# A change to a kernel

A Trainium2 kernel in raw Bass. Each change is traced through the code before it is run; then its result is given, and at the end why.

## The inputs

From the reference program:

~~~python
kernel_name = 'mk_adaln_d1_jaxref_r8_f4a0f6'
~~~

The reference program's inputs, by name, type and shape:

~~~text
L0_attn_x: float32 [2, 1024, 256]
L0_attn_Wq: float32 [256, 2048]
L0_attn_bq: float32 [2048]
L0_attn_Wk: float32 [256, 2048]
L0_attn_bk: float32 [2048]
L0_attn_Wv: float32 [256, 2048]
L0_attn_bv: float32 [2048]
L0_attn_Wo: float32 [2048, 256]
L0_attn_bo: float32 [256]
L0_ffn_wq_gate: int32 [704, 256]
L0_ffn_s_gate: float32 [704]
L0_ffn_wq_up: int32 [704, 256]
L0_ffn_s_up: float32 [704]
L0_ffn_wq_down: int32 [256, 704]
L0_ffn_s_down: float32 [256]
L0_c: float32 [2, 256]
L0_wmod: float32 [256, 1536]
~~~

## The kernel

This version passes the check below. Parts that the changes do not touch are left out, as marked.

~~~python
from contextlib import ExitStack
import numpy as np
import concourse.bass as bass
from concourse import mybir
F32 = mybir.dt.float32
F32R = mybir.dt.float32r
BF16 = mybir.dt.bfloat16
I32 = mybir.dt.int32
ALU = mybir.AluOpType
ACT = mybir.ActivationFunctionType
AX = mybir.AxisListType.X
P = 128
BATCH, SEQ, DIM = 2, 1024, 256
HEADS, DH = 16, 128
INNER = HEADS * DH
HID = 704
TOK = BATCH * SEQ
KT = DIM // P
NQ = SEQ // P
NTT = TOK // P
CH = 512
NCH = TOK // CH
HM = (HID + P - 1) // P
HLAST = HID - (HM - 1) * P
PAIRS = HEADS // 2
UNITS = 2 * BATCH
TILES = UNITS * NQ
EPS = 1e-5
SCALE = DH ** -0.5
WHOLE = 256.0
ZERO_POINT = 128.0
MASKED = -3.0e38
COL_BQ, COL_BK, COL_BV = 0, HEADS, 2 * HEADS
COL_C = 3 * HEADS
COL_SG = COL_C + BATCH * KT
COL_SU = COL_SG + HM
COL_SD = COL_SU + HM
NCOLS = COL_SD + KT
SROWS = NCOLS - COL_SG
MOD_SA, MOD_CA, MOD_SB, MOD_CB, MOD_GA, MOD_GB = (KT * j for j in range(6))
LATE_PAIRS = [(which, p) for p in range(HM // 2) for which in range(2)]
DOWN_PAIRS = HM // 2
GU = 8
GU_F32 = 4
MOMENTS_AT = {8: 3}
NEWTON_AT = {9: 3}
NORMAL_AT = {6: 2, 11: 3}
TURN_AT = {7: (4,), 8: (5,), 12: (6,), 13: (7,)}
RESIDUAL_AT = {0: ((2, 0), (2, 1)), 6: ((3, 0), (3, 1))}
LOW_AT = {0: 2, 1: 3, 8: 4, 9: 5, 13: 6, 14: 7}
PAUSE_AT = {2: 2, 9: 3}
OUT_TILES = [(2 * n, 2) for n in range(NTT // 2 - 2)] + [(n, 1) for n in range(NTT - 4, NTT)]
ORDER = [0, 7, 1, 6, 2, 5, 3, 4]
P_AT = [0, 1, 9, 11, 0, 3, 9, 13]
P_BLOCKS = 18
T_GROUPS = [(t + 4) // 4 for t in ORDER]
T_FIRST = [sum(T_GROUPS[:s]) for s in range(NQ)]
T_UNIT = sum(T_GROUPS)
ALL_UNITS = PAIRS * UNITS
WQ, WK, WV, WO = range(4)
TENSOR_PLAN = """make:K0+ make:Q0+ scores:0 turn:6.0- turn:7.0- scores:1 scores:2 turn:7.1- make:P0- turn:0.0
        make:P1- scores:3 turn:1.0 make:W00- make:K1+ scores:4 turn:1.1 make:W01- turn:2.0 make:Q1+
        make:W10- scores:5 turn:3.0 make:W11- turn:3.1 make:V0 turn:4.0 scores:6 make:V1 turn:5.0 scores:7
        turn:5.1"""
SCALAR_PLAN = """out:K0+ exp:7- turn:6.0- exp:0 split:V out:Q0+ turn:7.0- turn:7.1- high:P0- turn:0.0 exp:1 exp:2
        high:P1- high:K0+ high:Q0+ turn:1.0 out:K1+ turn:1.1 split:K exp:3 turn:2.0 exp:4 out:Q1+ turn:3.0
        split:Q exp:5 turn:3.1 turn:4.0 high:V0 high:K1+ high:V1 turn:5.0 exp:6 split:O turn:5.1 high:Q1+"""
VECTOR_PLAN = """max:0 turn:6.0- turn:7.0- turn:7.1- max:1 low:P0- add:K0+ max:2 turn:0.0 add:Q0+ low:P1- max:3
        sum:W00- turn:1.0 max:4 sum:W01- turn:1.1 turn:2.0 sum:W10- max:5 turn:3.0 sum:W11- add:K1+ turn:3.1
        turn:4.0 max:6 low:V0 add:Q1+ low:V1 max:7 turn:5.0 turn:5.1"""
POOL_PLAN = """rotate:K0+ split:V rotate:Q0+ low:K0+ low:Q0+ rotate:K1+ split:K rotate:Q1+ split:Q low:K1+ low:Q1+
        split:O"""
PLANS_30 = {
    TENSOR_PLAN: """make:K0+ make:Q0+ scores:0 turn:6.0- turn:7.0- scores:1 scores:2 turn:7.1- make:P0- turn:0.0
        make:P1- scores:3 turn:1.0 make:W00- make:K1+ scores:4 turn:1.1 make:W01- turn:2.0 make:Q1+
        make:W10- scores:5 turn:3.0 make:W11- make:L0 turn:3.1 make:L1 turn:4.0 scores:6 make:L2 make:L3 turn:5.0 scores:7
        make:L4 turn:5.1 make:L5""",
    SCALAR_PLAN: """out:K0+ exp:7- turn:6.0- exp:0 out:Q0+ turn:7.0- turn:7.1- float:3 high:P0- turn:0.0 exp:1 exp:2
        high:P1- high:K0+ high:Q0+ turn:1.0 out:K1+ turn:1.1 exp:3 turn:2.0 exp:4 out:Q1+ turn:3.0
        exp:5 turn:3.1 out:L0 turn:4.0 out:L1 high:K1+ out:L2 turn:5.0 out:L3 exp:6 turn:5.1 out:L4 high:Q1+ out:L5""",
    VECTOR_PLAN: """largest:0 max:0 turn:6.0- turn:7.0- turn:7.1- max:1 low:P0- add:K0+ max:2 turn:0.0 add:Q0+ largest:1
        low:P1- max:3 sum:W00- turn:1.0 max:4 sum:W01- turn:1.1 turn:2.0 sum:W10- max:5 turn:3.0 sum:W11- add:K1+ turn:3.1
        turn:4.0 max:6 largest:2 add:Q1+ max:7 turn:5.0 turn:5.1"""}
PLANS_31 = {
    TENSOR_PLAN: """make:K0+ make:Q0+ scores:0 turn:6.0- turn:7.0- scores:1 scores:2 turn:7.1- make:P0- turn:0.0
        make:P1- scores:3 turn:1.0 make:W00- make:X scores:4 turn:1.1 turn:2.0 make:W01- scores:5 make:D0 turn:3.0
        make:W10- turn:3.1 turn:4.0 make:W11- scores:6 make:D1 turn:5.0 scores:7 make:D2 turn:5.1""",
    SCALAR_PLAN: """out:K0+ exp:7- turn:6.0- exp:0 out:Q0+ turn:7.0- turn:7.1- high:P0- turn:0.0 exp:1 exp:2
        high:P1- turn:1.0 turn:1.1 exp:3 turn:2.0 exp:4 out:D0 turn:3.0
        exp:5 turn:3.1 turn:4.0 out:D1 exp:6 turn:5.0 out:D2 turn:5.1""",
    VECTOR_PLAN: """largest:3 max:0 turn:6.0- turn:7.0- turn:7.1- max:1 low:P0- max:2 turn:0.0 moments:0
        low:P1- max:3 sum:W00- turn:1.0 width:X max:4 turn:1.1 turn:2.0 sum:W01- max:5 turn:3.0 sum:W10- turn:3.1 turn:4.0
        sum:W11- max:6 max:7 turn:5.0 turn:5.1"""}
ENDING = {
    TENSOR_PLAN: """turn:6.0- turn:7.0- turn:7.1- make:P0- make:H0 make:H1 make:P1- ffn:0 make:W00- make:W01- make:H2 ffn:1
        make:W10- make:W11- make:H3 ffn:2 ffn:3 ffn:4 ffn:5""",
    SCALAR_PLAN: """exp:7- turn:6.0- turn:7.0- turn:7.1- normal:0 normal:1 normal:2 normal:3 high:P0- out:H0 out:H1
        normal:4 normal:5 normal:6 normal:7 high:P1- tanh:0 out:H2 tanh:1 gu:0 out:H3 tanh:2 gu:1 tanh:3 gu:2 tanh:4 gu:3
        tanh:5 gu:4""",
    VECTOR_PLAN: """newton:0 turn:6.0- turn:7.0- turn:7.1- moments:1 low:P0- newton:1 low:P1- ffn:0 sum:W00- sum:W01- ffn:1
        sum:W10- sum:W11- ffn:2 ffn:3 moments:2 ffn:4 newton:2 ffn:5"""}
UNIT_29 = {SCALAR_PLAN: """out:K0+ exp:7- turn:6.0- exp:0 out:Q0+ turn:7.0- turn:7.1- high:P0- turn:0.0 exp:1 float:0 exp:2
        high:P1- high:K0+ high:Q0+ turn:1.0 float:1 out:K1+ turn:1.1 exp:3 turn:2.0 exp:4 out:Q1+ float:2 turn:3.0
        exp:5 turn:3.1 turn:4.0 high:V0 high:K1+ high:V1 turn:5.0 exp:6 turn:5.1 high:Q1+"""}
def unit_plan(plan, u):
    out = []
    last = {ALL_UNITS - 3: UNIT_29, ALL_UNITS - 2: PLANS_30, ALL_UNITS - 1: PLANS_31, ALL_UNITS: ENDING}
    plan = last.get(u, {}).get(plan, plan)
    for token in plan.split():
        what, name = token.rstrip("+-").split(":")
        v = u + {"+": 1, "-": -1}.get(token[-1], 0)
        if what == "split":
            which = "QKVO".index(name)
            n = v // UNITS + (which != WO)
            if v % UNITS == (0 if which == WO else 2) and n < PAIRS and v < ALL_UNITS:
                out.append((what, which, n))
        elif name[0] in "LDHX":
            out.append((what, v, ({"L": "late", "D": "down", "H": "h", "X": "width"}[name[0]], int(name[1:] or 0))))
        elif what in ("float", "largest", "moments", "newton", "normal", "ffn", "tanh", "gu"):
            out.append((what, v, (int(name),)))
        elif name[0] in "KQ":
            if 1 <= v < ALL_UNITS:
                out.append((what, v, ("qk", v, int(name[0] == "K"), int(name[1]))))
            elif v == ALL_UNITS and what in ("make", "out") and name[1] == "0":
                out.append((what, v, ("gate", "KQ".index(name[0]))))
        elif name[0] == "V":
            piece = ("v", 2 * (v // UNITS) + 1 + v % UNITS // 2, v % 2 * 2 + int(name[1]))
            if v >= 0 and piece[1] < 2 * PAIRS:
                out.append((what, v, piece))
        elif v == -1 and name[0] == "P":
            out.append((what, v, ("v", 0, 2 + int(name[1]))))
        elif 0 <= v < ALL_UNITS:
            if name[0] == "P":
                out.append((what, v, ("pv", v, int(name[1]))))
            elif name[0] == "W":
                out.append((what, v, ("wo", v, int(name[1]), int(name[2]))))
            else:
                out.append((what, v, tuple(int(x) for x in name.split("."))))
    return out
FIRST_QK = [("qk", 0, 1, 0), ("qk", 0, 0, 0), ("qk", 0, 1, 1), ("qk", 0, 0, 1)]
FIRST_V = [("v", 0, 0), ("v", 0, 1)]
BEFORE_LOOP = FIRST_QK + FIRST_V + [piece for what, _, piece in unit_plan(TENSOR_PLAN, 0) if what == "make"]
PIECES = FIRST_QK + FIRST_V + [piece for u in range(ALL_UNITS + 1) for what, _, piece in unit_plan(TENSOR_PLAN, u)
                               if what == "make"]
PIECE_AT = {piece: n for n, piece in enumerate(PIECES)}
RANK = {piece: sum(other[0] == piece[0] for other in PIECES[:n]) for piece, n in PIECE_AT.items()}
PER_PASS = {"qk": 4 * UNITS, "v": 2 * UNITS, "pv": 2 * UNITS, "wo": 4 * UNITS, "gate": 0, "late": 0, "down": 0, "h": 0, "width": 0}
PIECES_PER_PASS = sum(PER_PASS.values())
class Span:
    def __init__(self, first, last, i=None):
        self.i = i
        self.units = range(first, last) if i is None else range(first + UNITS, last + UNITS)
    def work(self, plan):
        return [x for u in self.units for x in unit_plan(plan, u)]
    def count(self, n, per_round):
        return n if self.i is None else self.i * per_round + (n - per_round)
    def pieces(self, piece):
        return self.count(PIECE_AT[piece] + 1, PIECES_PER_PASS)
    def rank(self, piece, more=0):
        return self.count(RANK[piece] + more, PER_PASS[piece[0]])
    def bank(self, piece):
        return PIECE_AT[piece] % 2
    def before(self, piece):
        n = PIECE_AT[piece]
        return PIECES[n - 2] if n >= 2 else None
    def tiles(self, u, step):
        return self.count(u * NQ + step, TILES)
    def passes(self, n):
        return self.count(n, 1)
    def groups(self, u, step, more=0):
        return self.count(u * T_UNIT + T_FIRST[step] + more, UNITS * T_UNIT)
def unit_batch(u):
    return u // 2 % BATCH
def build(nc, x, wq, bq, wk, bk, wv, bv, wo, bo, wq_gate, s_gate, wq_up, s_up, wq_down, s_down, c, wmod,
          cos, sin, out):
    with ExitStack() as ctx:
        def sem(name):
            return ctx.enter_context(nc.semaphore(name))
        base = (nc.sbuf_base + 31) // 32 * 32
        KB = 1024
        A_HTH, A_HTL, A_Y = 0, 16 * KB, 32 * KB
        A_QK, A_V, A_PT = 48 * KB, 80 * KB, 112 * KB
        A_W, A_ROPE, A_RAW, A_P, A_SMALL = 148 * KB, 172 * KB, 188 * KB, 194 * KB, 194 * KB + 512 * P_BLOCKS
        A_WO, A_O = A_W + 12 * KB, A_W + 16 * KB
        small_at = [A_SMALL]
        def at(name, offset, shape, dt):
            return nc.alloc_sbuf_tensor_at(name, shape, dt, offset=base + offset)
        def small(name, shape, dt):
            size = int(np.prod(shape[1:])) * (2 if dt == BF16 else 4)
            t = at(name, small_at[0], shape, dt)
            small_at[0] += (size + 31) // 32 * 32
            return t
        hT_hi = at("hT_hi", A_HTH, [P, KT, TOK], F32R)
        hT_lo = at("hT_lo", A_HTL, [P, KT, TOK], F32R)
        y = at("y", A_Y, [P, NTT, DIM], F32)
        qk_hi = at("qk_hi", A_QK, [P, 2, 2, SEQ], F32R)
        qk_lo = at("qk_lo", A_QK + 16 * KB, [P, 2, 2, SEQ], F32R)
        v_hi = at("v_hi", A_V, [P, BATCH, NQ, 2 * DH], F32R)
        v_lo = at("v_lo", A_V + 16 * KB, [P, BATCH, NQ, 2 * DH], F32R)
        pT_hi = at("pT_hi", A_PT, [P, NQ + 1, CH], F32R)
        pT_lo = at("pT_lo", A_PT + 18 * KB, [P, NQ + 1, CH], F32R)
        w_hi = at("w_hi", A_W, [P, 3, KT, 2 * DH], F32R)
        w_lo = at("w_lo", A_W + 6 * KB, [P, 3, KT, 2 * DH], F32R)
        wo_hi = at("wo_hi", A_WO, [P, 2, DIM], F32R)
        wo_lo = at("wo_lo", A_WO + 2 * KB, [P, 2, DIM], F32R)
        o_hi = at("o_hi", A_O, [P, 2, CH], F32R)
        o_lo = at("o_lo", A_O + 4 * KB, [P, 2, CH], F32R)
        cos_sb = at("cos_sb", A_ROPE, [P, SEQ], F32)
        sin_sb = at("sin_sb", A_ROPE + 4 * KB, [P, SEQ], F32)
        straight = at("straight", A_ROPE + 8 * KB, [P, 2, CH], F32)
        swapped = at("swapped", A_ROPE + 12 * KB, [P, 2, CH], F32)
        w_raw = at("w_raw", A_RAW, [P, 3, KT, 2 * DH], F32)
        wo_raw = at("wo_raw", A_RAW + 4 * KB, [P, 2, DIM], F32)
        probs = at("probs", A_P, [P, P_BLOCKS * P], F32)
        ident = small("ident", [P, P], F32)
        mask_wide = small("mask_wide", [P, SEQ], BF16)
        cols = small("cols", [P, NCOLS], F32)
        bq_s = small("bq_s", [P, HEADS], F32)
        tanh_c = small("tanh_c", [P, BATCH * KT], F32)
        silu_c = small("silu_c", [P, BATCH * KT], F32)
        mod = small("mod", [P, 6 * KT, BATCH], F32)
        sign = small("sign", [P, 2 * KT, BATCH], F32)
        magnitude = small("magnitude", [P, 2 * KT, BATCH], F32)
        bn = small("bn", [P, NTT, 6], F32)
        mv = small("mv", [P, NTT, 2], F32)
        var = small("var", [P, NTT], F32)
        root = small("root", [P, NTT], F32)
        rstd = small("rstd", [P, NTT], F32)
        newton = small("newton", [P, NTT], F32)
        neg_max = small("neg_max", [P, NQ], F32)
        row_sum = small("row_sum", [P, 2, NQ], F32)
        inv_sum = small("inv_sum", [P, 2, NQ], F32)
        assert base + small_at[0] <= nc.sbuf_usable_end, (base + small_at[0], nc.sbuf_usable_end)
        x_in = at("x_in", A_QK, [P, NTT, DIM], F32)
        wmod_a = at("wmod_a", A_QK + 24 * KB, [P, KT, 4, DIM], F32)
        xn = at("xn", A_PT, [P, NTT, DIM], F32)
        h32 = at("h32", A_PT + 28 * KB, [P, 4, CH], F32)
        wmod_g = at("wmod_g", A_V + 8 * KB, [P, KT, 2, DIM], F32)
        wo_all = at("wo_all", A_Y, [P, HEADS, DIM], F32)
        straight_b = at("straight_b", A_V + 24 * KB, [P, 2, CH], F32)
        swapped_b = at("swapped_b", A_V + 28 * KB, [P, 2, CH], F32)
        b_rows = at("b_rows", A_P, [3 * HEADS, P], F32)
        c_rows = at("c_rows", A_P + 512, [BATCH * KT, P], F32)
        s_rows = at("s_rows", A_P + 1024, [SROWS, P], F32)
        bo_wide = at("bo_wide", A_P + 1536, [P, DIM], F32)
        x2 = at("x2", A_QK, [P, NTT, DIM], F32)
        int_main = [at("int_gate", A_HTH, [P, 4, DIM], I32), at("int_up", A_HTH + 8 * KB, [P, 4, DIM], I32)]
        f_main = [at("f_gate", A_HTH, [P, 4, DIM], F32), at("f_up", A_HTH + 8 * KB, [P, 4, DIM], F32)]
        int_rest = at("int_rest", A_HTL, [P, 2, HM - 4, DIM], I32)
        f_rest = at("f_rest", A_HTL, [P, 2, HM - 4, DIM], F32)
        int_down = at("int_down", A_RAW, [P, KT, HID], I32)
        f_down = at("f_down", A_RAW, [P, KT, HID], F32)
        wg_hi = [at("gate_hi", A_ROPE, [P, KT, HID], F32R), at("up_hi", A_ROPE + 5632, [P, KT, HID], F32R)]
        wg_full = [at("gate_full", A_V, [P, KT, HID], F32), at("up_full", A_V + 16 * KB, [P, KT, HID], F32)]
        wd_hi = at("wd_hi", A_W, [P, HM, DIM], F32R)
        wd_full = at("wd_full", A_QK + 16 * KB, [P, HM, DIM], F32)
        h2_32 = [at("h2_32a", A_HTH + 4 * KB, [P, 2, CH], F32), at("h2_32b", A_HTH + 12 * KB, [P, 2, CH], F32),
                 at("h2_32c", A_V + 8 * KB, [P, 2, CH], F32), at("h2_32d", A_V + 12 * KB, [P, 2, CH], F32)]
        g_row = [at("ga_row", A_V + 22 * KB, [P, BATCH, DIM], F32), at("gb_row", A_QK + 22 * KB, [P, BATCH, DIM], F32)]
        xn2 = [at("xn2_0", A_HTL + 4 * KB, [P, 4, DIM], F32), at("xn2_1", A_HTL + 12 * KB, [P, 4, DIM], F32),
               at("xn2_2", A_V + 24 * KB, [P, 4, DIM], F32), at("xn2_3", A_V + 28 * KB, [P, 4, DIM], F32)]
        gu = [at("gu_a", A_ROPE + 11 * KB, [P, 2, CH], F32), at("gu_b", A_PT + 32 * KB, [P, 2, CH], F32)]
        gu_hi = at("gu_hi", A_PT, [P, GU, CH], F32R)
        gu_lo = at("gu_lo", A_PT + 2 * KB * GU, [P, GU, CH], F32R)
        tanh_g = at("tanh_g", A_P, [P, 2, CH], F32)
        silu_g = at("silu_g", A_P + 4 * KB, [P, 2, CH], F32)
        half_sgu = small("half_sgu", [P, HM], F32)
        half_sg = small("half_sg", [P, HM], F32)
        guess = small("guess", [P, NTT], I32)
        shift_x2 = small("shift_x2", [P, NTT], F32)
        largest = small("largest", [P, 7], F32)
        largest_rest, largest_last = largest[:, 2:4], largest[:, 4:6]
        largest_of = small("largest_of", [P, 1], F32)
        largest_all = small("largest_all", [1, 1], F32)
        wide = small("wide", [1, 1], I32)
        assert base + small_at[0] <= nc.sbuf_usable_end, (base + small_at[0], nc.sbuf_usable_end)
        ps_s = ctx.enter_context(nc.psum_tensor("ps_s", [P, 2, SEQ], F32))
        ps_t = ctx.enter_context(nc.psum_tensor("ps_t", [P, 2, CH], F32))
        ps_r = ctx.enter_context(nc.psum_tensor("ps_r", [P, 2, CH], F32))
        zeroed = sem("zeroed")
        bq_ready = sem("bq_ready")
        consts_ready = sem("consts_ready")
        mask_ready = sem("mask_ready")
        c_ready = sem("c_ready")
        b_rows_ready = sem("b_rows_ready")
        s_rows_ready = sem("s_rows_ready")
        x_ready = [sem(f"x_ready{n}") for n in range(NCH)]
        wmod_a_ready = sem("wmod_a_ready")
        wmod_b_ready = sem("wmod_b_ready")
        tables_ready = sem("tables_ready")
        raw_ready = [sem(f"raw_{x}_ready") for x in ("wq", "wk", "wv", "wo")]
        wo_all_ready = sem("wo_all_ready")
        cols_turned = sem("cols_turned")
        cols_ready = sem("cols_ready")
        tanh_ready = sem("tanh_ready")
        silu_ready = sem("silu_ready")
        mod_made = sem("mod_made")
        mod_ready = sem("mod_ready")
# ... lines 299 to 377 left out
        def gu_at(n, size):
            return gu[n % GU_F32 // 2][0:size, n % 2, :]
# ... lines 380 to 391 left out
        def _(sp):
# ... lines 393 to 425 left out
            def run(ps):
                for u in ps.units:
                    n = u // UNITS + 1
                    qk = [piece for what, _, piece in unit_plan(TENSOR_PLAN, u) if what == "make" and piece[0] == "qk"]
# ... lines 430 to 483 left out
        def _(pool):
            pool.memset(s_rows[:, :], 0.0).then_inc(zeroed, 1)
            pool.memset(largest[:, :], 0.0).then_inc(largest_cleared, 1)
            pool.memset(ident[:, :], 0.0).then_inc(pool_chain, 1)
            pool.memset(mask_wide[:, :], 0.0).then_inc(pool_chain, 1)
            pool.wait_ge(pool_chain, 2)
            pool.affine_select(out=ident[:, :], in_=ident[:, :], compare_op=ALU.not_equal, fill=1.0, base=0,
# ... lines 491 to 517 left out
            def run(ps):
                for what, x, piece in ps.work(POOL_PLAN):
                    if what == "rotate":
                        rotate(ps, piece)
                    elif what == "low":
# ... lines 523 to 582 left out
        def _(act):
# ... lines 584 to 586 left out
            def qk_out(ps, piece):
# ... lines 588 to 595 left out
                nc.scalar.activation(rope_buffers(piece)[0][:, q, :], ps_r[:, ps.bank(piece), :], ACT.Identity, bias=bias,
                                     scale=SCALE if which == 0 else 1.0).then_inc(straight_ready, 1)
            def gate_out(ps, piece):
                act.wait_ge(piece_made, ps.pieces(piece))
                nc.scalar.activation(g_row[piece[1]][:, :, :],
                                     ps_r[:, ps.bank(piece), :].rearrange("p (b n) -> p b n", b=BATCH), ACT.Copy)\
# ... lines 602 to 607 left out
            def v_high(ps, piece):
                _, pb, j = piece
                act.wait_ge(piece_made, ps.pieces(piece))
                nc.scalar.activation(v_hi[:, pb % BATCH, 2 * j:2 * j + 2, :],
                                     ps_r[:, ps.bank(piece), :].rearrange("p (t n) -> p t n", t=2),
                                     ACT.Copy).then_inc(v_hi_ready, 1)
            def o_high(ps, piece):
                act.wait_ge(piece_made, ps.pieces(piece))
                nc.scalar.activation(o_hi[:, piece[2], :], ps_r[:, ps.bank(piece), :], ACT.Copy).then_inc(o_hi_ready, 1)
# ... lines 617 to 629 left out
            def h_out(n):
# ... lines 631 to 634 left out
                src, shift, gain = ps_t[:, n % 2, :], mod[:, k, b:b + 1], mod[:, KT + k, b:b + 1]
# ... lines 636 to 667 left out
            def turn_out(ps, u, step, j):
                k0, k1 = groups_of(ORDER[step])[j]
                act.wait_ge(turned, ps.groups(u, step, j + 1))
                nc.scalar.activation(
                    turned_at(ORDER[step], k0, k1)(pT_hi),
                    ps_t[:, (T_FIRST[step] + j) % 2, 0:(k1 - k0) * P].rearrange("p (k q) -> p k q", q=P),
                    ACT.Copy).then_inc(pT_hi_ready, 1)
            def exponentials(ps, u, step):
# ... lines 676 to 679 left out
                nc.scalar.activation(probs[:, P_AT[step] * P:(P_AT[step] + t + 1) * P], ps_s[:, step % 2, 0:(t + 1) * P],
# ... lines 681 to 692 left out
            def late_out(ps, piece):
                which, first, size = late_span(piece[1])
                act.wait_ge(piece_made, ps.pieces(piece))
                nc.scalar.activation(wg_full[which][:, :, first:first + size],
                                     ps_r[:, ps.bank(piece), 0:KT * size].rearrange("p (k h) -> p k h", k=KT), ACT.Copy)\
                    .then_inc(late_full, 1)
            def down_out(ps, piece):
                n, bank = piece[1], ps.bank(piece)
                act.wait_ge(piece_made, ps.pieces(piece))
                if n < DOWN_PAIRS - 1:
                    ins = nc.scalar.activation(wd_full[:, 2 * n:2 * n + 2, :],
                                               ps_r[:, bank, :].rearrange("p (m d) -> p m d", m=2), ACT.Copy)
                else:
                    nc.scalar.activation(wd_full[:, 2 * n, :], ps_r[:, bank, 0:DIM], ACT.Copy)
                    ins = nc.scalar.activation(wd_full[0:HLAST, 2 * n + 1, :], ps_r[0:HLAST, bank, DIM:2 * DIM], ACT.Copy)
                ins.then_inc(down_full, 1)
            def normal(t):
# ... lines 710 to 718 left out
            def h_piece_out(ps, piece):
                act.wait_ge(piece_made, ps.pieces(piece))
                h2_parts(piece[1], ps_r[:, ps.bank(piece), :])
            def h2_out(n):
                act.wait_ge(xn2_turned, n + 1 - GROUPS4 // 2)
                act.wait_ge(h2_ready, n - 3)
                h2_parts(n, ps_t[:, n % 2, :])
# ... lines 726 to 748 left out
            def do(ps, what, x, piece):
                if what == "exp":
                    exponentials(ps, x, *piece)
                elif what == "turn":
# ... lines 753 to 757 left out
                elif what == "normal":
                    normal(*piece)
                elif what == "tanh":
                    gate_tanh(*piece)
                elif what == "gu":
# ... lines 763 to 774 left out
            for n in range(HM, NCH * HM):
                gate_tanh(n)
                gu_high(n - 1)
                if n in NORMAL_AT:
                    for t in range(4):
                        normal(4 * NORMAL_AT[n] + t)
# ... lines 781 to 784 left out
        def _(dve):
# ... lines 786 to 791 left out
            def norm(src, dst, tiles, tile_ready, done):
                moments(src, tiles, tile_ready)
                reciprocal_roots(tiles)
                normalise(src, dst, tiles, done)
            def moments(src, tiles, tile_ready):
# ... lines 797 to 806 left out
            def reciprocal_roots(tiles):
# ... lines 808 to 811 left out
                link(nc.vector.tensor_tensor(newton[:, part], rstd[:, part], rstd[:, part], ALU.mult))
                link(nc.vector.tensor_tensor(newton[:, part], newton[:, part], var[:, part], ALU.mult))
                link(nc.vector.tensor_scalar(newton[:, part], newton[:, part], -0.5, 1.5, ALU.mult, ALU.add))
                link(nc.vector.tensor_tensor(rstd[:, part], rstd[:, part], newton[:, part], ALU.mult))
# ... lines 816 to 845 left out
            def v_low(ps, piece):
# ... lines 847 to 849 left out
                nc.vector.tensor_tensor(v_lo[part], ps_r[:, ps.bank(piece), :].rearrange("p (t n) -> p t n", t=2),
                                        v_hi[part].bitcast(F32), ALU.subtract).then_inc(v_ready, 1)
            def o_low(ps, piece):
                chunk = piece[2]
                dve.wait_ge(o_hi_ready, ps.rank(piece, 1))
                nc.vector.tensor_tensor(o_lo[:, chunk, :], ps_r[:, ps.bank(piece), :], o_hi[:, chunk, :].bitcast(F32),
# ... lines 856 to 904 left out
            def turn_low(ps, u, step, j):
# ... lines 906 to 908 left out
                nc.vector.tensor_tensor(
                    turned_at(t, k0, k1)(pT_lo),
                    ps_t[:, (T_FIRST[step] + j) % 2, 0:(k1 - k0) * P].rearrange("p (k q) -> p k q", q=P),
                    turned_at(t, k0, k1)(pT_hi).bitcast(F32), ALU.subtract).then_inc(pT_ready, 1)
            def wo_add(ps, piece):
# ... lines 914 to 919 left out
                for s in range(2):
                    t = 4 * chunk + 2 * j + s
                    tt = unit_batch(u) * NQ + t
                    ins = nc.vector.scalar_tensor_tensor(
                        y[:, tt, :], ps_r[:, ps.bank(piece), s * DIM:s * DIM + DIM], inv_sum[:, u % 2, t:t + 1],
# ... lines 925 to 937 left out
            def x2_roots(n):
# ... lines 939 to 942 left out
                for step in range(3):
                    link(nc.vector.scalar_tensor_tensor(newton[:, part], root_of, -0.5, root_of, ALU.mult, ALU.mult))
                    link(nc.vector.tensor_tensor(newton[:, part], newton[:, part], var[:, part], ALU.mult))
                    link(nc.vector.scalar_tensor_tensor(rstd[:, part] if step == 2 else root_of, newton[:, part], 1.5, root_of,
# ... lines 947 to 971 left out
            def weights_width(ps, piece):
                dve.wait_ge(piece_made, ps.pieces(piece))
                link(nc.vector.tensor_reduce(largest_all[:, :], ps_r[0:1, ps.bank(piece), 0:P], AX, ALU.max))
# ... lines 975 to 987 left out
            def do(ps, what, x, piece):
# ... lines 989 to 992 left out
                elif what == "turn":
                    turn_low(ps, x, *piece)
                elif what == "moments":
                    x2_moments(*piece)
                elif what == "newton":
# ... lines 998 to 1000 left out
                elif what == "ffn":
# ... lines 1002 to 1004 left out
            def run(ps):
                for work in ps.work(VECTOR_PLAN):
# ... lines 1007 to 1028 left out
            for j in range(4):
                dve.wait_ge(down_made, (NCH - 1) * 2 + j + 1)
                finish(NTT - 4 + j, 1, (ps_r, ps_t)[j // 2][:, j % 2, None, 0:DIM])
        @block.tensor
        def _(pe):
# ... lines 1034 to 1070 left out
            def make(ps, piece):
                wait_bank(ps, piece)
                dst = ps_r[:, ps.bank(piece), :]
# ... lines 1074 to 1089 left out
                elif piece[0] == "pv":
                    _, u, chunk = piece
                    b, d0 = unit_batch(u), u % 2 * DH
                    if u % 2 == 0 and chunk == 0:
                        pe.wait_ge(v_ready, ps.rank(("v", u // 2, 3), 1))
                    step = max(s for s in range(NQ) if ORDER[s] // 4 == chunk)
                    pe.wait_ge(pT_ready, ps.groups(u, step, T_GROUPS[step]))
                    n_keys = 4 * chunk + 4
                    for k in range(n_keys):
                        q0 = max(0, k - 4 * chunk) * P
                        slot, col = (k, 0) if chunk == 0 else (8 - k, q0)
                        ins = three(dst[:, q0:CH], (v_hi[:, b, k, d0:d0 + DH], v_lo[:, b, k, d0:d0 + DH]),
                                    (pT_hi[:, slot, col:col + CH - q0], pT_lo[:, slot, col:col + CH - q0]),
                                    k == 0, k == n_keys - 1)
                elif piece[0] == "late":
                    which, first, size = late_span(piece[1])
                    pe.wait_ge(wf_ready[which if first < 4 * P else 2], 1)
                    for k in range(KT):
                        for h0 in range(0, size, P):
                            rows = min(P, size - h0)
                            ins = nc.tensor.transpose(dst[:, k * size + h0:k * size + h0 + rows],
                                                      f_at(which, (first + h0) // P)[0:rows, k * P:k * P + P],
                                                      ident[0:rows, 0:rows])
                elif piece[0] == "down":
                    pe.wait_ge(wf_ready[3], 1)
                    for m in (2 * piece[1], 2 * piece[1] + 1):
                        size = P if m < HM - 1 else HLAST
                        for k in range(KT):
                            at_ = m % 2 * DIM + k * P
                            ins = nc.tensor.transpose(dst[0:size, at_:at_ + P], f_down[:, k, m * P:m * P + size], ident[:, :])
                elif piece[0] == "width":
                    pe.wait_ge(largest_ready, 1)
                    ins = nc.tensor.transpose(dst[0:1, 0:P], largest_of[:, :], ident[:, :])
                elif piece[0] == "h":
                    k, chunk = piece[1] % KT, piece[1] // KT
                    pe.wait_ge(xn2_ready, 4 * chunk + 4)
                    for t in range(4):
                        ins = nc.tensor.transpose(dst[:, t * P:t * P + P], xn2[chunk][:, t, k * P:k * P + P], ident[:, :])
                elif piece[0] == "gate":
                    pe.wait_ge(gates_ready, 1)
                    for b in range(BATCH):
                        for k in range(KT):
                            column = mod[:, (MOD_GA, MOD_GB)[piece[1]] + k, b:b + 1]
                            ins = nc.tensor.matmul(dst[:, b * DIM + k * P:b * DIM + k * P + P],
                                                   column.broadcast_to([P, P]), ident[:, :], start=True, stop=True)
                else:
                    _, u, chunk, j = piece
                    if j == 0:
                        pe.wait_ge(o_ready, ps.rank(("pv", u, chunk), 1))
                    if u % UNITS == 0 and j == 0 and chunk == 0:
                        pe.wait_ge(w_ready[WO], ps.passes(u // UNITS + 1))
                    for s in range(2):
                        q0 = (2 * j + s) * P
                        ins = three(dst[:, s * DIM:s * DIM + DIM],
                                    (o_hi[:, chunk, q0:q0 + P], o_lo[:, chunk, q0:q0 + P]),
                                    (wo_hi[:, u % 2, :], wo_lo[:, u % 2, :]), True, True)
                ins.then_inc(piece_made, 1)
            def scores(ps, u, step):
                t = ORDER[step]
                if u * NQ + step == 0:
                    pe.wait_ge(cols_ready, 3)
                    pe.wait_ge(attn_bias_ready, 1)
                elif u * NQ + step == 1:
                    pe.wait_ge(mod_ready, 2)
                else:
                    pe.wait_ge(exp_ready, ps.tiles(u, step - 1))
                if step < 2:
                    pe.wait_ge(qk_ready, ps.count(4 * u + (2 if t < 4 else 4), PER_PASS["qk"]))
                q = qk_at(u % 2, 0, t * P, P)
                for k0 in range(0, (t + 1) * P, CH):
                    size = min(CH, (t + 1) * P - k0)
                    ins = three(ps_s[:, step % 2, k0:k0 + size], q, qk_at(u % 2, 1, k0, size), True, True)
                ins.then_inc(scores_ready, 1)
            def turn(ps, u, step, j):
                t = ORDER[step]
                k0, k1 = groups_of(t)[j]
                if j == 0:
                    pe.wait_ge(exp_ready, ps.tiles(u, step + 1))
                bank = (T_FIRST[step] + j) % 2
                if u * T_UNIT + T_FIRST[step] + j >= 2:
                    pe.wait_ge(pT_ready, ps.groups(u, step, j - 1))
                for k in range(k0, k1):
                    at_ = (k if t < 4 else k0 + k1 - 1 - k) - k0
                    ins = nc.tensor.transpose(ps_t[:, bank, at_ * P:at_ * P + P],
                                              probs[:, (P_AT[step] + k) * P:(P_AT[step] + k) * P + P], ident[:, :])
                ins.then_inc(turned, 1)
            pe.wait_ge(consts_ready, 1)
            def turn_rows(src, size, n):
                nc.tensor.transpose(ps_s[:, 0, COLS_BANK[n]:COLS_BANK[n] + size], src[:, :], ident[0:size, 0:size])\
                    .then_inc(cols_turned, 1)
            def modulation(n):
                for j in ((0, 1), (2, 3, 4, 5))[n]:
                    for k in range(KT):
                        for kk in range(KT):
                            at_ = CH * n + (KT * (j - 2 * n) + k) * BATCH
                            src = wmod_a[:, kk, j, k * P:k * P + P] if j < 4 else wmod_g[:, kk, j - 4, k * P:k * P + P]
                            ins = nc.tensor.matmul(ps_s[:, 1, at_:at_ + BATCH], src,
                                                   silu_c[:, kk:BATCH * KT:KT], start=kk == 0, stop=kk == KT - 1)
                ins.then_inc(mod_made, 1)
            pe.wait_ge(c_ready, 16)
            turn_rows(c_rows, BATCH * KT, 0)
            pe.wait_ge(silu_ready, 1)
            pe.wait_ge(wmod_a_ready, 32)
            modulation(0)
            pe.wait_ge(b_rows_ready, 48)
            turn_rows(b_rows, 3 * HEADS, 1)
            def turn_tokens(tile, bank, ready, n, done):
                k, chunk = n % KT, n // KT
                pe.wait_ge(ready, chunk + 1)
                for t in range(4):
                    ins = nc.tensor.transpose(ps_t[:, bank, t * P:t * P + P], tile(4 * chunk + t)[:, k * P:k * P + P],
                                              ident[:, :])
                ins.then_inc(done, 1)
            def turn_xn(n):
                if n >= 2:
                    pe.wait_ge(hhi_ready, n - 1)
                turn_tokens(lambda t: xn[:, t, :], n % 2, xn_ready, n, xn_turned)
            for n in range(GROUPS4 // 2):
                turn_xn(n)
            pe.wait_ge(w_ready[WK], 1)
            for n, piece in enumerate(FIRST_QK):
                pe.wait_ge(hT_ready, KT * (n // 2) + KT)
                make(Span(0, 0), piece)
            pe.wait_ge(w_ready[WV], 1)
            for piece in FIRST_V:
                make(Span(0, 0), piece)
            turn_xn(GROUPS4 // 2)
            turn_xn(GROUPS4 // 2 + 1)
            pe.wait_ge(cols_ready, 2)
            pe.wait_ge(wo_all_ready, 32)
            for h in range(HEADS):
                ins = nc.tensor.matmul(ps_s[:, 0, CH:CH + DIM], cols[:, COL_BV + h:COL_BV + h + 1].broadcast_to([P, P]),
                                       wo_all[:, h, :], start=h == 0, stop=h == HEADS - 1)
            ins.then_inc(attn_bias_made, 1)
            for n in range(GROUPS4 // 2 + 2, GROUPS4):
                turn_xn(n)
            pe.wait_ge(s_rows_ready, 80)
            turn_rows(s_rows, SROWS, 2)
            pe.wait_ge(wmod_b_ready, 64)
            modulation(1)
            def do(ps, what, x, piece):
                if what == "scores":
                    scores(ps, x, *piece)
                elif what == "turn":
                    turn(ps, x, *piece)
                else:
                    make(ps, piece)
            def run(ps):
                for work in ps.work(TENSOR_PLAN):
                    do(ps, *work)
            run(Span(0, 1))
            pe.wait_ge(hT_ready, GROUPS4)
            pe.wait_ge(v_ready, sum(piece[0] == "v" for piece in BEFORE_LOOP))
            pe.wait_ge(straight_ready, sum(piece[0] == "qk" for piece in BEFORE_LOOP))
            with pe.Fori(0, LAST) as i:
                run(Span(1, 1 + UNITS, i))
            run(Span(1 + LAST * UNITS, ALL_UNITS))
            def turn_xn2(n):
                k, chunk = n % KT, n // KT
                if n - 2 >= GROUPS4 // 2:
                    pe.wait_ge(h2_hi_ready, n - 1)
                pe.wait_ge(xn2_ready, 4 * chunk + 4)
                for t in range(4):
                    ins = nc.tensor.transpose(ps_t[:, n % 2, t * P:t * P + P], xn2[chunk][:, t, k * P:k * P + P], ident[:, :])
                ins.then_inc(xn2_turned, 1)
            def down(n, j, wide_weights):
                pe.wait_ge(gu_split, n * HM + HM)
                if n == 0:
# ... lines 1258 to 1296 left out
            def chunks(wide_weights):
                ending = Span(ALL_UNITS, ALL_UNITS + 1)
                for what, x, piece in ending.work(TENSOR_PLAN):
                    if what == "ffn":
# ... lines 1301 to 1314 left out
                outs = [ps[:, j, 0:DIM] for ps in (ps_r, ps_t) for j in range(2)]
# ... lines 1316 to 1350 left out
~~~

## The check

Each version is built for the chip and then run in the instruction-level simulator with its race detector on. The run must end, and the outputs must be finite and agree with the reference within bounds. A version can fail by a data race, a semaphore race, a deadlock, NaN or inf, wrong values, a read of memory that it has not written, or a refusal by the build. The simulator fills memory that was never written with NaN and refuses most reads of bytes that still belong to an earlier tile.

## Change 1, to the kernel above

~~~diff
--- before.py
+++ after.py
@@ -212,7 +212,10 @@
         w_raw = at("w_raw", A_RAW, [P, 3, KT, 2 * DH], F32)
         wo_raw = at("wo_raw", A_RAW + 4 * KB, [P, 2, DIM], F32)
         probs = at("probs", A_P, [P, P_BLOCKS * P], F32)
+        probs_r = at("probs_r", A_P, [P, P_BLOCKS * P], F32R)
+        ident_at = small_at[0]
         ident = small("ident", [P, P], F32)
+        ident_r = at("ident_r", ident_at, [P, P], F32R)
         mask_wide = small("mask_wide", [P, SEQ], BF16)
         cols = small("cols", [P, NCOLS], F32)
         bq_s = small("bq_s", [P, HEADS], F32)
@@ -1170,8 +1173,8 @@
                     pe.wait_ge(pT_ready, ps.groups(u, step, j - 1))
                 for k in range(k0, k1):
                     at_ = (k if t < 4 else k0 + k1 - 1 - k) - k0
-                    ins = nc.tensor.transpose(ps_t[:, bank, at_ * P:at_ * P + P],
-                                              probs[:, (P_AT[step] + k) * P:(P_AT[step] + k) * P + P], ident[:, :])
+                    ins = nc.tensor.transpose(ps_t[:, bank, at_ * P:at_ * P + P].bitcast(F32R),
+                                              probs_r[:, (P_AT[step] + k) * P:(P_AT[step] + k) * P + P], ident_r[:, :])
                 ins.then_inc(turned, 1)
             pe.wait_ge(consts_ready, 1)
             def turn_rows(src, size, n):
~~~

### Trace

1. Hunk 1 adds `probs_r`, F32R, `[P, P_BLOCKS * P]` at `A_P`, the offset of `probs`. It also saves `ident_at = small_at[0]` and adds `ident_r`, F32R, `[P, P]`, at that offset. Hunk 2, inside `turn`, changes all three operands of the transpose: output `ps_t[...]` bitcast to F32R, data `probs_r`, identity `ident_r`. No semaphore, bank, slot, count or loop changes.

2. Do the aliases cover the same bytes? `probs` is 18 * 128 * 4 = 9216 bytes per partition at `A_P`; `probs_r` has the same shape and element size. `ident_at` is read before `ident = small(...)`, and `small` places its tensor at `small_at[0]` before it advances it, so `ident_r` occupies exactly the 512 bytes of `ident`. `at` does not move `small_at`, so `mask_wide` and every later small tensor stay put. The space total does not grow. Closed by `t = at(name, small_at[0], shape, dt)`.

3. Who writes the bytes under `probs_r`? Only `nc.scalar.activation(probs[:, P_AT[step] * P:...]`, as F32. At u=1, step 0: t=0, one block at P_AT 0. Step 1: t=7, blocks 1 to 8. Step 7: t=4, P_AT 13, blocks 13 to 17, the last of 18. `turn` reads `(P_AT[step] + k) * P` with k at most t, so the same blocks as before. The wait `pe.wait_ge(exp_ready, ps.tiles(u, step + 1))` stands before group j == 0, and the second group of a tile follows on the same queue. The bytes are written and ordered before the read.

4. Who writes `ident_r`? Pool's `memset` and `affine_select` on `ident`, with `pe.wait_ge(consts_ready, 1)` standing before any call of `turn`. The increment of `consts_ready` is in a left-out line; its placement is unaltered. The values are 0.0 and 1.0, which any reduced-precision float format holds exactly. Closed for the identity.

5. Is the output legal? The Trainium skill's PSUM page says that a transpose writes the input dtype uncast, so F32R in with F32R out is the matching pair, and the element remains 4 bytes. The paired-halfword rule concerns 1- and 2-byte transposes only. A group has up to 4 blocks, 4 * 128 * 4 = 2048 bytes: one bank. Each block is one transpose and nothing accumulates, so `has_written` plays no part. Closed.

6. Do the readers still see the same thing? `turn_out` reads `ps_t` as F32 into `pT_hi`; `turn_low` subtracts `pT_hi` from `ps_t` as F32. They are correct if the transposed words arrive intact.

7. Does the F32R transpose keep all bits? The kernel splits matmul operands into hi and lo, which shows that an F32R product loses low bits. Were the transpose to round likewise, `ps_t` would hold rounded probabilities and `pT_lo` would be about 0, an error of the order of the lost low bits, while `row_sum` would still come from full values. The PSUM page's "write the input dtype uncast" points to a data move without arithmetic rounding. The Trainium skill does not state bit-exactness for F32R transposes by name, so a modest risk of wrong values remains, limited by the small size of such an error.

8. May the builder demand that F32R operands come from instructions that write F32R? Elsewhere the F32R tensors that are visible as matmul operands have F32R destinations: `pT_hi`, `v_lo`, `o_hi`. Here the producer writes `probs` as F32, and the F32R name is a separate tensor over it. No printed line or skill statement sets such a rule for a transpose; the risk stays open without a line that fails.

9. Ordering of the banks: `bank = (T_FIRST[step] + j) % 2` and the wait on `pT_ready` for `ps.groups(u, step, j - 1)` are unchanged. For u=0, step 0, j=0 there is no wait; step 1, j=0 has T_FIRST 1 and none; step 1, j=1 is group 2 and waits for pT_ready >= 1, the first group drained. A faster transpose alters timing only. The next `exp` over `probs` depends on left-out waits, whose `turned` increments still sit on the last transpose of each group. PE matmuls complete in issue order by the tensor-engine page, so that increment covers the group.

10. Weighing: layout, coverage, ordering and output dtype close. What remains is step 8 (a build check on F32R producers) and step 7 (rounding), both possible, neither shown. The riskiest new access is the read of `probs_r`; its bytes are closed by the wait on `exp_ready`, and its value by the uncast transpose. The forecast is a pass, with a build refusal the likeliest alternative.

Verdict before the run: it passes the check (chance of passing: 66 in 100).

### Result

The version read memory that it had not written, or went out of bounds.

~~~text
RuntimeError: Attempt to read data for sbuf tensor ident_r_73 (id: 30) accessed memory that's potentially conflicting with
  - ident_72 (line 187, 
~~~

## Trying a fix

The message refuses a read through `ident_r_73` (id 30) of bytes that conflict with `ident_72`; line 187 goes with `ident_72`, and the text is cut there. `ident_r` is placed at `ident_at`, exactly over `ident`, in hunk 1. Only `ident` is ever written, by Pool's `memset` and `affine_select`; no printed line writes through `ident_r`. So the transposes in `turn`, changed by hunk 2, read bytes that belong to another tensor, although `consts_ready` orders the values. Equal addresses do not make a second allocation share its writes. `probs_r` is not written either: `exponentials` writes `probs` alone. A repair can read each tensor through the handle that was written, retyped to F32R. A bitcast at the two operands does that, whereas writing through the F32R names could round the probabilities.

~~~diff
--- before.py
+++ after.py
@@ -213,8 +213,5 @@
         wo_raw = at("wo_raw", A_RAW + 4 * KB, [P, 2, DIM], F32)
         probs = at("probs", A_P, [P, P_BLOCKS * P], F32)
-        probs_r = at("probs_r", A_P, [P, P_BLOCKS * P], F32R)
-        ident_at = small_at[0]
         ident = small("ident", [P, P], F32)
-        ident_r = at("ident_r", ident_at, [P, P], F32R)
         mask_wide = small("mask_wide", [P, SEQ], BF16)
         cols = small("cols", [P, NCOLS], F32)
@@ -1175,5 +1172,6 @@
                     at_ = (k if t < 4 else k0 + k1 - 1 - k) - k0
                     ins = nc.tensor.transpose(ps_t[:, bank, at_ * P:at_ * P + P].bitcast(F32R),
-                                              probs_r[:, (P_AT[step] + k) * P:(P_AT[step] + k) * P + P], ident_r[:, :])
+                                              probs[:, (P_AT[step] + k) * P:(P_AT[step] + k) * P + P].bitcast(F32R),
+                                              ident[:, :].bitcast(F32R))
                 ins.then_inc(turned, 1)
             pe.wait_ge(consts_ready, 1)
~~~

Both operands now name the tensors that Pool and the scalar engine write, so no foreign owner remains, and the waits on `consts_ready` and `exp_ready` still order them. Space and counts return to those of the kernel above. The new risk is a build rule that F32R operands need an F32R producer, which the separate names may have hidden. Rounding in the transpose was never reached and could still spoil `pT_lo`. A pass remains likelier. Chance of passing: 77 in 100.

The patched version was refused by the build.

~~~text
DOES NOT COMPILE: [INTERNAL_ERROR] [NCC_INLA001] Unhandled exception with message: === BIR verification failed ===
Reason: Instruction output is consumed by FP32r matmult I-3493 but is not rounded to FP32r
Instruction: I-377
Opcode: TensorScalarAffineSelect
Instruction Source: (TensorScalarAffineSelect: I-377)Source Kernel "kernel:"File "kernel.py",line 490
Output index: 0
Argument AP:
Access Pattern: [[128,128],[1,128]]
Offset: 0
Memory Location: {ident_71}@SB<0,224384>(128x512)#Internal DebugInfo: <ident_71||[128, 128]>
~~~

### A second try, on top of the first

The first try stopped at an earlier gate: build verification refused it, so its cure for the tensor conflict was not run. Its bitcasts tied the F32R operands to their real producers and exposed a rule that the separate names had hidden. Output 0 of I-377, `TensorScalarAffineSelect` at line 490, writes `ident` as F32, yet FP32r matmult I-3493 consumes it. The access pattern `[[128,128],[1,128]]` is the whole 128 by 128 identity. The `memset` before it is fully overwritten. Step 8 of the trace left this rule open. The scalar engine's write of `probs` in `exponentials` has the same slip, though the message names only `ident_71`. Both producers have to write F32R. Bitcasting their outputs leaves every F32 user of `ident` alone; 0.0 and 1.0 are exact. The probabilities will likely be rounded before the turn.

~~~diff
--- before.py
+++ after.py
@@ -488,5 +488,5 @@
             pool.memset(mask_wide[:, :], 0.0).then_inc(pool_chain, 1)
             pool.wait_ge(pool_chain, 2)
-            pool.affine_select(out=ident[:, :], in_=ident[:, :], compare_op=ALU.not_equal, fill=1.0, base=0,
+            pool.affine_select(out=ident[:, :].bitcast(F32R), in_=ident[:, :], compare_op=ALU.not_equal, fill=1.0, base=0,
                                pattern=[[-1, P]], channel_multiplier=1).then_inc(consts_ready, 1)
             pool.affine_select(out=mask_wide[:, SEQ - P:SEQ], in_=mask_wide[:, SEQ - P:SEQ], compare_op=ALU.is_ge,
@@ -678,5 +678,6 @@
                 if u * NQ + step >= 3:
                     act.wait_ge(turned, ps.groups(*divmod(u * NQ + step - 2, NQ)))
-                nc.scalar.activation(probs[:, P_AT[step] * P:(P_AT[step] + t + 1) * P], ps_s[:, step % 2, 0:(t + 1) * P],
+                nc.scalar.activation(probs[:, P_AT[step] * P:(P_AT[step] + t + 1) * P].bitcast(F32R),
+                                     ps_s[:, step % 2, 0:(t + 1) * P],
                                      ACT.Exp, bias=neg_max[:, t:t + 1], scale=-1.0,
                                      accum_out=row_sum[:, u % 2, t:t + 1]).then_inc(exp_ready, 1)
~~~

Both producers of the F32R transposes now write F32R, so the verifier's stated reason goes, and each read still uses the tensor that was written. Layout, waits and counts stay. The main risk is accuracy: rounded probabilities leave `pT_lo` near zero, and the bounds are not printed. A left-out F32 writer, or a refusal of the Pool output type, could also stop it. A pass is somewhat likelier than not. Chance of passing: 57 in 100.

The patched version passed the check.

The pass confirms that reads through `probs` and `ident`, with F32R outputs at both producers, satisfy the build and the simulator; the patched version was not run on a chip. This cures the fault and keeps the F32R transpose. What it likely gives up is the low bits of the probabilities, and with them the use of `pT_lo`; the pass shows only that the outputs stay within bounds. Both messages name only the identity; that `probs` falls under the build's rule too is inferred, and the `probs` hunk was not tested alone.

## Why change 1 failed

The check's rule decides first: the simulator "refuses most reads of bytes that still belong to an earlier tile", and a write made under the old name leaves them with that tile. Before the change, `turn` read `probs` and `ident` under the names that their producers write, so the rule was met.

The second fault falls under a build rule: the output of an instruction such as `affine_select` that an FP32r matmult consumes has to be written rounded to FP32r. A bitcast at the reader does not meet it for such a producer; that output has to be F32R. As F32 transposes, these lines had been outside that rule.

On a chip this fault harms nothing: both names cover the same 512 bytes per partition, and `pe.wait_ge(consts_ready, 1)` stands before any `turn`. Whether an F32R transpose keeps every bit is not run.

The trace in hindsight. Step 4 went wrong. Step 3 names the F32 write of `probs` and concludes "The bytes are written and ordered before the read". Step 4 ends "Closed for the identity" in the same way. Both took a write under one name to count for another, and for the identity that was the error. The "Only" of step 3 is also too strong, though it did not cause this failure: `s_rows`, placed at `A_P + 1024`, lies on the same bytes, and `pool.memset(s_rows[:, :], 0.0)` writes them. Step 10 calls the bytes of `probs_r` "closed by the wait on `exp_ready`"; a wait orders the read but does not change which tensor the bytes belong to.

The printed code shows the contrast: where it rereads F32R data as F32 it bitcasts the same tensor, as in `v_hi[part].bitcast(F32)`. Those bitcasts go from F32R to F32, however; the other direction also asks something of the producer.

Step 8 asked the right question about the build, which the separate names answered falsely: the first version got past the build, and the rule appeared once the reads named the real tensors. The address, block and group counts of steps 2, 3 and 9 hold. The rounding doubt of step 7 is not settled: the patched version turns probabilities that were likely rounded before the transpose, so its pass does not show that the transpose itself keeps all bits.

To carry over. When a change adds a second allocated tensor over live bytes to view them in another dtype, check that all the bytes read are written under the new name before the first read, or bitcast the tensor that was written instead; under this checker, for most reads, a write through the old name does not count. When the new dtype is F32R and a matmul or a transpose on the tensor engine consumes the data, check also that the producer writes F32R, and what that rounding costs.
